# A change to a kernel

A Trainium2 kernel in Tile for eight cores. Each change is traced through the code before it is run; then its result is given, and at the end why.

## The reference

~~~python
import numpy as np
import jax
import jax.numpy as jnp
def _softmax(x, axis=-1):
    return jax.nn.softmax(x, axis=axis)
def _gelu(x):
    return jax.nn.gelu(x, approximate=True)
def _silu(x):
    return jax.nn.silu(x)
def _sigmoid(x):
    return jax.nn.sigmoid(x)
def _layernorm(x, axis=-1, eps=1e-05):
    m = jnp.mean(x, axis=axis, keepdims=True)
    v = jnp.var(x, axis=axis, keepdims=True)
    return (x - m) / jnp.sqrt(v + eps)
def _scatter_add(tgt, idx, src, axis=0):
    return tgt.at[idx].add(src)
def _segment_sum(src, seg, n):
    return jax.ops.segment_sum(src, seg, n)
kernel_name = 'mk_sandwich_d1_jaxref_r8_5de0bf'
def setup_float32(seed: int=0):
    np.random.seed(seed)
    _w = jnp.asarray
    def _L0_attn_setup():
        import jax, jax.numpy as jnp
        import numpy as np
        H = 16
        D = 64
        E = 128
        NEG_INF = float('-inf')
        def _layer_norm(x, g, b, eps=1e-05):
            mu = jnp.mean(x, axis=-1, keepdims=True)
            var = jnp.mean(jnp.square(x - mu), axis=-1, keepdims=True)
            return (x - mu) * jax.lax.rsqrt(var + eps) * g + b
        key = jax.random.key(0)
        ks = jax.random.split(key, 10)
        B, S = (2, 256)
        sc_in = 1.0 / np.sqrt(E)
        sc_h = 1.0 / np.sqrt(H * D)
        return {'x': jax.random.normal(ks[0], (B, S, E), jnp.float32), 'ln_g': jnp.ones((E,), jnp.float32), 'ln_b': jnp.zeros((E,), jnp.float32), 'wq': jax.random.uniform(ks[1], (E, H * D), jnp.float32, -sc_in, sc_in), 'bq': jnp.zeros((H * D,), jnp.float32), 'wk': jax.random.uniform(ks[2], (E, H * D), jnp.float32, -sc_in, sc_in), 'bk': jnp.zeros((H * D,), jnp.float32), 'wv': jax.random.uniform(ks[3], (E, H * D), jnp.float32, -sc_in, sc_in), 'bv': jnp.zeros((H * D,), jnp.float32), 'w0': jax.random.uniform(ks[4], (H * D, E), jnp.float32, -sc_h, sc_h), 'b0': jnp.zeros((E,), jnp.float32)}
    _L0_attn_in = _L0_attn_setup()
    def _L0_ffn_setup():
        import jax, jax.numpy as jnp
        import numpy as np
        B, L, H = (32, 64, 128)
        E, R, TOP_K = (8, 16, 2)
        def _gates(cls, router_w):
            logits = jnp.einsum('bh,eh->be', cls, router_w)
            top_vals, top_idx = jax.lax.top_k(logits, TOP_K)
            mask = jnp.full_like(logits, -jnp.inf)
            rows = jnp.arange(logits.shape[0])[:, None]
            mask = mask.at[rows, top_idx].set(top_vals)
            return jax.nn.softmax(mask, axis=1)
        key = jax.random.key(0)
        k1, k2, k3, k4 = jax.random.split(key, 4)
        x = jax.random.normal(k1, (B, L, H), dtype=jnp.float32)
        router_w = jax.random.normal(k2, (E, H), dtype=jnp.float32) * 0.02
        lora_down = jax.random.normal(k3, (E, R, H), dtype=jnp.float32) * (1.0 / np.sqrt(H))
        lora_up = jax.random.normal(k4, (E, H, R), dtype=jnp.float32) * (1.0 / np.sqrt(R))
        return {'x': x, 'router_w': router_w, 'lora_down': lora_down, 'lora_up': lora_up}
    _L0_ffn_in = _L0_ffn_setup()
    _d = {'L0_attn_x': _L0_attn_in['x'], 'L0_attn_ln_g': _L0_attn_in['ln_g'], 'L0_attn_ln_b': _L0_attn_in['ln_b'], 'L0_attn_wq': _L0_attn_in['wq'], 'L0_attn_bq': _L0_attn_in['bq'], 'L0_attn_wk': _L0_attn_in['wk'], 'L0_attn_bk': _L0_attn_in['bk'], 'L0_attn_wv': _L0_attn_in['wv'], 'L0_attn_bv': _L0_attn_in['bv'], 'L0_attn_w0': _L0_attn_in['w0'], 'L0_attn_b0': _L0_attn_in['b0'], 'L0_ffn_router_w': _L0_ffn_in['router_w'], 'L0_ffn_lora_down': _L0_ffn_in['lora_down'], 'L0_ffn_lora_up': _L0_ffn_in['lora_up']}
    _x0 = _d['L0_attn_x']
    _d['L0_attn_x'] = jax.random.normal(jax.random.fold_in(jax.random.key(0), 1), (4, 1024, 128), dtype=_x0.dtype)
    del _x0
    return _d
def reference_float32(L0_attn_x, L0_attn_ln_g, L0_attn_ln_b, L0_attn_wq, L0_attn_bq, L0_attn_wk, L0_attn_bk, L0_attn_wv, L0_attn_bv, L0_attn_w0, L0_attn_b0, L0_ffn_router_w, L0_ffn_lora_down, L0_ffn_lora_up):
    def _L0_attn_ref(x, ln_g, ln_b, wq, bq, wk, bk, wv, bv, w0, b0):
        import jax, jax.numpy as jnp
        import numpy as np
        H = 16
        D = 64
        E = 128
        NEG_INF = float('-inf')
        def _layer_norm(x, g, b, eps=1e-05):
            mu = jnp.mean(x, axis=-1, keepdims=True)
            var = jnp.mean(jnp.square(x - mu), axis=-1, keepdims=True)
            return (x - mu) * jax.lax.rsqrt(var + eps) * g + b
        B, S, _ = x.shape
        residual = x
        xn = _layer_norm(x, ln_g, ln_b)
        q = (xn @ wq + bq).reshape(B, S, H, D).transpose(0, 2, 1, 3)
        k = (xn @ wk + bk).reshape(B, S, H, D).transpose(0, 2, 1, 3)
        v = (xn @ wv + bv).reshape(B, S, H, D).transpose(0, 2, 1, 3)
        scores = jnp.einsum('bhqd,bhkd->bhqk', q, k) / jnp.sqrt(jnp.float32(D))
        mask = jnp.tril(jnp.ones((S, S), bool), k=-1)
        scores = jnp.where(mask, NEG_INF, scores)
        a = jax.nn.softmax(scores, axis=-1)
        h = jnp.einsum('bhqk,bhkd->bhqd', a, v)
        h = h.transpose(0, 2, 1, 3).reshape(B, S, H * D)
        return h @ w0 + b0 + residual
    def _L0_ffn_ref(x, router_w, lora_down, lora_up):
        import jax, jax.numpy as jnp
        import numpy as np
        B, L, H = (32, 64, 128)
        E, R, TOP_K = (8, 16, 2)
        def _gates(cls, router_w):
            logits = jnp.einsum('bh,eh->be', cls, router_w)
            top_vals, top_idx = jax.lax.top_k(logits, TOP_K)
            mask = jnp.full_like(logits, -jnp.inf)
            rows = jnp.arange(logits.shape[0])[:, None]
            mask = mask.at[rows, top_idx].set(top_vals)
            return jax.nn.softmax(mask, axis=1)
        gates = _gates(x[:, 0, :], router_w)
        down = jnp.einsum('blh,erh->bler', x, lora_down)
        weighted = jnp.einsum('bler,ehr,be->blh', down, lora_up, gates)
        return x + weighted
    x = L0_attn_x
    x = x + _layernorm(_L0_attn_ref(_layernorm(x, axis=-1), L0_attn_ln_g, L0_attn_ln_b, L0_attn_wq, L0_attn_bq, L0_attn_wk, L0_attn_bk, L0_attn_wv, L0_attn_bv, L0_attn_w0, L0_attn_b0), axis=-1)
    x = x + _layernorm(_L0_ffn_ref(_layernorm(x, axis=-1), L0_ffn_router_w, L0_ffn_lora_down, L0_ffn_lora_up), axis=-1)
    return x
_drawn_inputs = setup_float32
def setup_float32(seed=0):
    import zlib
    import numpy as np
    out = dict(_drawn_inputs(seed))
    spreads = {'L0_attn_ln_g': (1.0, 0.6),
     'L0_attn_ln_b': (0.0, 0.325),
     'L0_attn_bq': (0.0, 0.8),
     'L0_attn_bk': (0.0, 2.0),
     'L0_attn_bv': (0.0, 0.28),
     'L0_attn_b0': (0.0, 0.1)}
    factors = {'L0_attn_wq': 7.414, 'L0_attn_wk': 7.365}
    for name, (base, spread) in spreads.items():
        noise = np.random.default_rng([zlib.crc32(name.encode()), seed]).standard_normal(out[name].shape)
        drawn = base * np.exp(spread * noise) if base else spread * noise
        out[name] = jnp.asarray(drawn.astype(out[name].dtype))
    for name, factor in factors.items():
        out[name] = (out[name] * factor).astype(out[name].dtype)
    return out
def setup_inputs():
    return {k: jnp.asarray(v).astype(jnp.bfloat16) for k, v in setup_float32(0).items()}
def reference(**inputs):
    out = reference_float32(**{k: v.astype(jnp.float32) for k, v in inputs.items()})
    return jax.tree.map(lambda v: v.astype(jnp.bfloat16), out)
~~~

## The kernel

This version passes the check below. Parts that the changes do not touch are left out, as marked.

~~~python
import concourse.bass as bass
import concourse.tile as tile
from concourse import mybir
from concourse.dve_ops import TENSOR_TENSOR_REDUCE_ADD_MIN
from concourse.kernels.custom_comms.operand import get_peer_info
from concourse.libnrt import PhysicalAddress
from concourse.replica_groups import logical_to_physical_core_id
BF = mybir.dt.bfloat16
F32 = mybir.dt.float32
U32 = mybir.dt.uint32
ALU = mybir.AluOpType
ACT = mybir.ActivationFunctionType
X = mybir.AxisListType.X
ET = mybir.EngineType
GROUPS = [list(range(8))]
EPS = 1e-5
NB = 8
NS = 4
NT = 3
ORDER = (7, 6, 0, 1, 2, 3, 4, 5)
def input_shard_spec():
    return {
        "L0_attn_x": (("core_a", "core_b"), None, None),
        "L0_attn_wq": (None, "hbm"),
        "L0_attn_wk": (None, "hbm"),
        "L0_attn_wv": (None, "hbm"),
        "L0_attn_bq": ("hbm",),
        "L0_attn_bk": ("hbm",),
    }
def _peer(arm, rank):
    phys = logical_to_physical_core_id(arm.logical - arm.logical % 8 + rank, arm.node_id_4)
    info = get_peer_info(arm.pa, PhysicalAddress.from_phys(phys, node_id=arm.node_id_4))
    return info.peer_pid, info.peer_routing_id, info.peer_dma_mask
def _engines_between(arm, src, dst):
    base = arm.logical - arm.logical % 8
    a, b = (PhysicalAddress.from_phys(logical_to_physical_core_id(base + r, arm.node_id_4), node_id=arm.node_id_4)
            for r in (src, dst))
    return bin(get_peer_info(a, b).peer_dma_mask).count("1")
class Clock:
    def __init__(self):
        self.pe = self.dve = self.act = self.pool = 0.0
        self.s = [0.0] * NS
        self.si = 0
        self.tp = [0.0] * NT
        self.ti = 0
        self.o = 0.0
    def misc(self, until):
        self.s[self.si] = until
        self.si = (self.si + 1) % NS
    def on(self, eng, ns, after=0.0):
        t = max(getattr(self, eng), self.pe, after) + ns
        setattr(self, eng, t)
        return t
def kernel(tc, ins, outs):
# ... lines 55 to 57 left out
    def col(d):
        return d[:].rearrange("(c p) -> p c", p=128)
    import contextlib
    es = contextlib.ExitStack()
    with es:
        cp = es.enter_context(tc.sbuf_pool(name="const", bufs=1))
# ... lines 64 to 66 left out
        ps_s = es.enter_context(tc.psum_pool(name="ps_s", bufs=NS))
        ps_t = es.enter_context(tc.psum_pool(name="ps_t", bufs=NT))
        ps_o = es.enter_context(tc.psum_pool(name="ps_o", bufs=1))
        snd = [cp.tile([128, 2, 128], BF, name=f"snd{t}") for t in range(4)]
        rcv = [cp.tile([128, 128], BF, name=f"rcv{t}") for t in range(4)]
        gb = [cp.tile([128, 8, 128], BF, name=f"gb{t}") for t in range(4)]
        weffs = cp.tile([128, 128], BF, name="weffs")
        weffr = cp.tile([128, 2, 128], BF, name="weffr")
        x_sb = cp.tile([128, NB, 128], BF, name="x_sb")
        xv = x_d[0].rearrange("(t p) e -> p t e", p=128)
        wq = cp.tile([128, 512], BF, name="wq")
        wk = cp.tile([128, 512], BF, name="wk")
        wv = cp.tile([128, 512], BF, name="wv")
        small = cp.tile([128, 18], BF, name="small")
        w0 = cp.tile([128, 8, 128], BF, name="w0")
        b0b = cp.tile([128, 128], BF, name="b0b")
        x_own = cp.tile([128, 4, 128], BF, name="x_own")
        rw = cp.tile([8, 128], BF, name="rw")
        ld = cp.tile([128, 128], BF, name="ld")
        lu = cp.tile([128, 8, 16], BF, name="lu")
# ... lines 87 to 94 left out
        nc.scalar.dma_start(out=small[:, 6:10], in_=col(ins["L0_attn_bk"]))
        nc.sync.dma_start(out=wv[:], in_=ins["L0_attn_wv"][:, :])
        ident = cp.tile([128, 128], BF, name="ident")
        mask = cp.tile([128, 1024], BF, name="mask")
        maskT = cp.tile([128, 128], BF, name="maskT")
        emask = cp.tile([128, 8], F32, name="emask")
        epst = cp.tile([128, 2], F32, name="epst")
        kb = cp.tile([128, 4, 1024], BF, name="kb")
        qT = cp.tile([128, 4, 1024], BF, name="qT")
        kT = cp.tile([128, 4, 1024], BF, name="kT")
        qa = cp.tile([128, 4, 1024], BF, name="qa")
        ka = cp.tile([128, 4, 1024], BF, name="ka")
        va = cp.tile([128, NB, 8, 65], BF, name="va")
        smallf = cp.tile([128, 10], F32, name="smallf")
        ONES = 0x3F803F80
        nc.vector.memset(mask[:, 512:1024], 0.0)
        nc.vector.memset(ident[:], 0.0)
        nc.vector.memset(epst[:, 0:1], EPS)
        nc.vector.memset(epst[:, 1:2], EPS * EPS)
        mhalf = cp.tile([128, 4], F32, name="mhalf")
        nc.vector.memset(mhalf[:], -0.5)
        nc.vector.memset(mask[:, 0:512], 0.0)
        nc.vector.memset(maskT[:], 0.0)
        nc.vector.memset(qa[64:128].rearrange("p c n -> p (c n)").bitcast(U32), 0)
        nc.gpsimd.affine_select(out=ident[:], in_=ident[:], compare_op=ALU.not_equal, fill=1.0,
                                base=0, pattern=[[-1, 128]], channel_multiplier=1)
        nc.gpsimd.affine_select(out=mask[:, 0:128], in_=mask[:, 0:128], compare_op=ALU.is_ge, fill=-1e30,
                                base=0, pattern=[[1, 128]], channel_multiplier=-1)
        nc.gpsimd.affine_select(out=maskT[:], in_=maskT[:], compare_op=ALU.is_ge, fill=-1e30,
                                base=0, pattern=[[-1, 128]], channel_multiplier=1)
        nc.gpsimd.memset(kb[0:64].rearrange("p c n -> p (c n)").bitcast(U32), 0)
        nc.gpsimd.memset(ka[64:128].rearrange("p c n -> p (c n)").bitcast(U32), 0)
        nc.gpsimd.memset(va[:, :, :, 64:65], 1.0)
        nc.gpsimd.memset(emask[:], 1.0)
        nc.gpsimd.affine_select(out=emask[:], in_=emask[:], compare_op=ALU.is_ge, fill=0.0,
                                base=0, pattern=[[-16, 8]], channel_multiplier=1)
        nc.gpsimd.affine_select(out=emask[:], in_=emask[:], compare_op=ALU.is_ge, fill=0.0,
                                base=15, pattern=[[16, 8]], channel_multiplier=-1)
        nc.gpsimd.tensor_copy(out=smallf[:, 0:2], in_=small[:, 0:2])
        nc.gpsimd.tensor_copy(out=smallf[:, 2:10], in_=small[:, 2:10])
        nc.gpsimd.memset(ka[64:65].rearrange("p c n -> p (c n)").bitcast(U32), ONES)
        nc.gpsimd.memset(kb[0:1].rearrange("p c n -> p (c n)").bitcast(U32), ONES)
        nmbs = [cp.tile([128, 2, 128], BF, name=f"nmb{k}") for k in range(3)]
        for t in nmbs:
            nc.gpsimd.memset(t[:].rearrange("p h c -> p (h c)").bitcast(U32), 0)
        mv = cp.tile([128, NB, 2], F32, name="mv")
        lnv = cp.tile([128, NB], F32, name="lnv")
        rs = cp.tile([128, NB], F32, name="rs")
        zn = cp.tile([128, NB, 128], BF, name="zn")
        xnT = cp.tile([128, NB * 128], BF, name="xnT")
        xhb = cp.tile([128, 4, 128], F32, name="xhb")
        mvo = cp.tile([128, 4, 2], F32, name="mvo")
        xc = cp.tile([128, 4, 128], F32, name="xc")
        own = cp.tile([128, 4, 128], F32, name="own")
        w0o = cp.tile([128, 4, 128], BF, name="w0o")
        weff = cp.tile([128, 128], BF, name="weff")
        rwT = cp.tile([128, 8], BF, name="rwT")
        luT = cp.tile([128, 128], BF, name="luT")
# ... lines 153 to 155 left out
        warm = ps_s.tile([128, 512], F32, name="warm", tag="s")
        for _ in range(11):
            nc.tensor.matmul(warm[:], lhsT=mask[:, 512:640], rhs=mask[:, 512:1024], start=True, stop=True)
        def ln_stats(hh):
            ts = range(hh * 4, hh * 4 + 4)
            sts = []
            for t in ts:
                st = wp.tile([128, 6], F32, name="st", bufs=4)
                nc.vector.bn_stats(out=st[:], in_=x_sb[:, t])
                sts.append(st)
            for t, st in zip(ts, sts):
                nc.vector.bn_aggr(out=mv[:, t], in_=st[:])
            tsl = slice(hh * 4, hh * 4 + 4)
            nc.scalar.activation(out=lnv[:, tsl], in_=mv[:, tsl, 1], func=ACT.Ln, bias=epst[:, 1:2], scale=1.0 + EPS)
            nc.scalar.activation(out=rs[:, tsl], in_=lnv[:, tsl], func=ACT.Exp, scale=-0.5)
        def ln_apply(hh):
            pT = ps_s.tile([128, 4, 128], BF, name="pT", tag="s")
            for t in range(hh * 4, hh * 4 + 4):
                nc.vector.tensor_scalar(out=zn[:, t], in0=x_sb[:, t], scalar1=mv[:, t, 0:1], scalar2=rs[:, t:t + 1],
                                        op0=ALU.subtract, op1=ALU.mult)
                nc.tensor.transpose(pT[:, t - hh * 4], zn[:, t], ident[:])
                if hh == 1:
                    nc.tensor.matmul(warm[:, 0:192], lhsT=mask[:, 512:640], rhs=mask[:, 512:704], start=True, stop=True)
            if hh == 1:
                for _ in range(2):
                    nc.tensor.matmul(warm[:], lhsT=mask[:, 512:640], rhs=mask[:, 512:1024], start=True, stop=True)
            nc.scalar.activation(out=xnT[:, hh * 512:(hh + 1) * 512], in_=pT[:].rearrange("p t e -> p (t e)"),
                                 func=ACT.Identity, scale=smallf[:, 0:1], bias=smallf[:, 1:2])
        m = Clock()
        done = set()
        def less_busy():
            return "act" if m.act <= m.dve + 100 else "dve"
        def copy(out, in_, c_dve, c_act):
            eng = less_busy()
            (nc.scalar.copy if eng == "act" else nc.vector.tensor_copy)(out=out, in_=in_)
            t = m.on(eng, c_act if eng == "act" else c_dve, m.pe + 60)
            m.misc(t)
            return t
        def evac(eng, out, in_, bias):
            if eng == "act":
                nc.scalar.activation(out=out, in_=in_, func=ACT.Identity, bias=bias)
            else:
                nc.vector.tensor_scalar(out=out, in0=in_, scalar1=bias, scalar2=None, op0=ALU.add)
        def proj_qk(c, n):
            sl = slice(n * 512, (n + 1) * 512)
            for w, dst, b in ((wq, qT, 2), (wk, kT, 6)):
                p = ps_s.tile([128, 512], F32, name="pqk", tag="s")
                nc.tensor.matmul(p[:], lhsT=w[:, c * 128:(c + 1) * 128], rhs=xnT[:, sl], start=True, stop=True)
                m.pe = max(m.pe, m.s[m.si]) + 266
                eng = less_busy()
                evac(eng, dst[:, c, sl], p[:], smallf[:, b + c:b + 1 + c])
                m.s[m.si] = m.on(eng, 571 if eng == "act" else 658)
                m.si = (m.si + 1) % NS
            if c % 2:
                cs = slice(c - 1, c + 1)
                nc.sync.dma_start(out=ka[0:64, cs, sl], in_=kT[0:64, cs, sl])
                nc.sync.dma_start(out=kb[64:128, cs, sl], in_=kT[64:128, cs, sl])
                nc.sync.dma_start(out=qa[0:64, cs, sl], in_=qT[0:64, cs, sl])
            done.add(("qk", c, n))
        def proj_v(j):
            p = ps_t.tile([128, 512], F32, name="pv", tag="tp")
            nc.tensor.matmul(p[:], lhsT=xnT[:, j * 128:(j + 1) * 128], rhs=wv[:], start=True, stop=True)
            m.pe = max(m.pe, m.tp[m.ti]) + 266
            eng = less_busy()
            (nc.scalar.copy if eng == "act" else nc.vector.tensor_copy)(
                out=va[:, j, :, 0:64], in_=p[:].rearrange("p (h d) -> p h d", h=8))
            m.tp[m.ti] = m.on(eng, 478 if eng == "act" else 598)
            m.ti = (m.ti + 1) % NT
            done.add(("v", j))
        nmb = {}
        nm1 = {}
        left = {}
        fin = []
        fin_done = set()
        ready = {}
        def visit(i, pair):
            w = (NB - i) * 128
            if i not in nmb:
                nmb[i] = nmbs[len(nmb) % 3]
                nm1[i] = wp.tile([128, 2, 4], F32, name="nm1") if w > 512 else None
            if not state.get("tiled"):
                m.pe += 110
            segs = []
            sps = [ps_s.tile([128, 512], F32, name="sp", tag="s") for _ in pair]
            m.pe = max(m.pe, m.s[m.si], m.s[(m.si + 1) % NS])
            o = 0
            for k in range(len(pair[0])):
                for sp, bank in zip(sps, pair):
                    c, hh, s, n = bank[k]
                    rows = slice(hh * 64, hh * 64 + 64)
                    nc.tensor.matmul(sp[:, o:o + n], lhsT=qT[rows, c, i * 128:(i + 1) * 128],
                                     rhs=kT[rows, c, i * 128 + s:i * 128 + s + n], start=True, stop=True)
                    segs.append((sp[:, o:o + n], bank[k]))
                m.pe += n * 0.513 + 4
                o += n
            for bank in pair:
                for (_, _, _, n) in bank:
                    m.on("dve", n * 1.04 + 78, m.pe + 100)
                m.s[m.si] = m.dve + 80
                m.si = (m.si + 1) % NS
            state["tiled"] = m.pe
            for sp, (c, hh, s, n) in segs:
                k = hh * 2 + c % 2
                last = s + n == w
                junk = jp.tile([128, 512], BF, name="junk")
                nc.vector.custom_op(TENSOR_TENSOR_REDUCE_ADD_MIN, out=junk[:, 0:n], in0=sp,
                                    in1=mask[:, s:s + n], s0=3e38 if s == 0 else nm1[i][:, c // 2, k:k + 1], s1=-1.0,
                                    accum_out=(nmb if last else nm1)[i][:, c // 2, k:k + 1])
                if last:
                    left[i, c // 2] = left.get((i, c // 2), 4) - 1
                    if not left[i, c // 2]:
                        fin.append((m.dve + 500, i, c // 2))
        def finish_max(i, hf):
            fin_done.add((i, hf))
            isl = slice(i * 128, (i + 1) * 128)
            cs = slice(hf * 2, hf * 2 + 2)
            pm = ps_s.tile([128, 128], BF, name="pm", tag="s")
            nc.tensor.transpose(pm[:], nmb[i][:, hf], ident[:])
            m.pe += 70
            ready[i, hf] = m.pe + 1e5
            yield m.pe + 150
            nmr = wp.tile([4, 128], BF, name="nmr")
            copy(nmr[:], pm[0:4, :], 131, 158)
            nc.sync.dma_start(out=qa[64:65, cs, isl], in_=nmr[0:2])
            nc.sync.dma_start(out=qT[0:1, cs, isl], in_=nmr[2:4])
            ready[i, hf] = m.s[m.si - 1] + 3200
        hT = {}
        ho = {}
        state = {"o": None}
        def st_exp(i, blocks):
            isl = slice(i * 128, (i + 1) * 128)
            in_s = not a_q and m.s[m.si] < m.tp[m.ti]
            tp = (ps_s if in_s else ps_t).tile([128, 4, 128], F32, name="tp", tag="s" if in_s else "tp")
            m.pe = max(m.pe, m.s[m.si] if in_s else m.tp[m.ti])
            for k, (c, hh, j) in enumerate(blocks):
                kk, qq, K = (ka, qa, 128) if hh == 0 else (kb, qT, 128)
                if j == i:
                    nc.tensor.matmul(tp[:, k], lhsT=ident[:], rhs=maskT[:], start=True, stop=False)
                    m.pe += 69
                nc.tensor.matmul(tp[:, k], lhsT=kk[0:K, c, j * 128:(j + 1) * 128], rhs=qq[0:K, c, isl],
                                 start=j != i, stop=True)
                m.pe += 69
            pt = ptp.tile([128, 4, 128], BF, name="pt")
# ... lines 299 to 302 left out
            else:
                m.tp[m.ti] = free
                m.ti = (m.ti + 1) % NT
            return pt, m.act + 300
        def av(i, blocks, pt):
            for k, (c, hh, j) in enumerate(blocks):
                h = c * 2 + hh
                hx = h % 4
                if hx == 0 and j == i:
                    state["o"] = ps_o.tile([128, 4, 65], F32, name="op")
                    m.pe = max(m.pe, m.o)
                op = state["o"]
                nc.tensor.matmul(op[:, hx], lhsT=pt[:, k], rhs=va[:, j, h], start=j == i, stop=j == NB - 1)
                m.pe += 36
                if hx == 3 and j == NB - 1:
                    gens.append([norm(i, h // 4, op), 0.0])
                    step(gens[-1])
        def norm(i, g, op):
            if g == 0:
                ho[i] = wp.tile([128, 512], BF, name="ho")
            hov = ho[i][:, g * 256:(g + 1) * 256].rearrange("p (h d) -> p h d", h=4)
            rz = wp.tile([128, 4], F32, name="rz")
# ... lines 325 to 330 left out
            else:
                oe = wp.tile([128, 4, 65], F32, name="oe")
# ... lines 333 to 344 left out
        gens = []
        def step(g):
            try:
                g[1] = next(g[0])
            except StopIteration:
                gens.remove(g)
        def out_proj(t, bb, po):
            for c in range(4):
                nc.tensor.matmul(po[:, bb], lhsT=hT[t][:, bb, c], rhs=w0o[:, c], start=c == 0, stop=c == 3)
            m.pe += 4 * 69
        def tail(i):
            t = i // 2
            first = t not in hT
            if first:
                hT[t] = wp.tile([128, 2, 4, 128], BF, name="hT")
            last = i == ORDER[-1]
            if last:
                po = ps_s.tile([128, 2, 128], F32, name="po", tag="s")
                out_proj(t, 1 - i % 2, po)
                m.misc(m.pe + 1e4)
            ph = ps_s.tile([128, 4, 128], BF, name="ph", tag="s")
# ... lines 366 to 382 left out
            else:
                po = ps_s.tile([128, 2, 128], F32, name="po", tag="s")
# ... lines 385 to 406 left out
        def rsqrt(out, var):
            nc.gpsimd.tensor_scalar(out=out, in0=var, scalar1=EPS, scalar2=None, op0=ALU.add)
            nc.gpsimd.tensor_tensor(out=out, in0=out, in1=mhalf[:, 0:out.shape[1]], op=ALU.pow)
        def sum_sq(in_, name):
            sq = wp.tile([128, 128], BF, name="sq", bufs=4)
            ss = wp.tile([128, 1], F32, name=name, bufs=4)
            nc.scalar.activation(out=sq[:], in_=in_, func=ACT.Square, accum_out=ss[:])
            return ss
        def rstd(ss, bias, name):
            r = wp.tile([128, 1], F32, name=name, bufs=4)
            nc.scalar.activation(out=r[:], in_=ss[:], func=ACT.Ln, bias=bias, scale=1.0 / 128)
            nc.scalar.activation(out=r[:], in_=r[:], func=ACT.Exp, scale=-0.5)
            return r
        def post(t):
            e, en, c_tt = (nc.vector, "dve", 202) if not a_q else (nc.gpsimd, "pool", 381)
            y = wp.tile([128, 128], F32, name="y", bufs=4)
# ... lines 423 to 426 left out
            xb = wp.tile([128, 128], BF, name="xb", bufs=4)
            x1 = wp.tile([128, 128], F32, name="x1", bufs=4)
# ... lines 429 to 432 left out
            pz = ps_s.tile([128, 128], BF, name="pz", tag="s")
# ... lines 434 to 436 left out
            eb = wp.tile([128, 1], F32, name="eb", bufs=4)
# ... lines 438 to 440 left out
            xT = wp.tile([128, 128], BF, name="xT", bufs=4)
            yield copy(xT[:], pz[:], 131, 158) + 100
            if t == 0:
                z = wp.tile([128, 128], BF, name="z")
# ... lines 445 to 448 left out
                pz = ps_s.tile([128, 128], BF, name="pz", tag="s")
# ... lines 450 to 452 left out
                zT = wp.tile([128, 128], BF, name="zT")
# ... lines 454 to 457 left out
            pf = ps_s.tile([128, 128], F32, name="pf", tag="s")
# ... lines 459 to 462 left out
            if a_q or b_q:
                f = wp.tile([128, 128], F32, name="f", bufs=4)
# ... lines 465 to 482 left out
        def store(t):
            ov = out_d[:, :, :].rearrange("b (t h p) e -> t h p b e", h=2, p=128)[t]
            for arm in tc.SwitchCoreId([ET.SP], n=128):
                if arm.logical % 8 == 0:
                    for h in range(2):
                        nc.sync.dma_start(out=ov[h], in_=gb[t][:].rearrange("p (b h) e -> h p b e", h=2)[h])
        def prep_late():
            nc.sync.dma_start(out=w0[:], in_=ins["L0_attn_w0"][:, :].rearrange("(c p) e -> p c e", p=128))
            nc.sync.dma_start(out=small[:, 10:18], in_=col(ins["L0_attn_bv"]))
            nc.sync.dma_start(out=b0b[:], in_=ins["L0_attn_b0"][:].partition_broadcast(128))
            half_s = nc.sync.snap(nc.sync.partition_id() % 2)
            nc.sync.dma_start(out=x_own[:], in_=x_d[0].rearrange("(t h p) e -> h p t e", h=2, p=128)[bass.ds(half_s, 1)]
                              .rearrange("o p t e -> (o p) t e"))
            nc.sync.dma_start(out=rw[:], in_=ins["L0_ffn_router_w"][:, :])
            nc.sync.dma_start(out=ld[:], in_=ins["L0_ffn_lora_down"][:, :, :].rearrange("e r h -> (e r) h"))
            nc.sync.dma_start(out=lu[:], in_=ins["L0_ffn_lora_up"][:, :, :].rearrange("e h r -> h e r"))
            yield m.pe + 7000
            bvb = cp.tile([128, 8, 128], BF, name="bvb")
            ro = cp.tile([128, 4], F32, name="ro")
            nc.vector.tensor_copy(out=mvo[:], in_=mv[:].rearrange("p (t h) s -> p t h s", h=2)[:, :, bass.ds(half_v, 1)]
                                  .rearrange("p t o s -> p t (o s)"))
            rsqrt(ro[:], mvo[:, :, 1])
            nc.gpsimd.tensor_copy(out=bvb[:], in_=small[:, 10:18].unsqueeze(2).to_broadcast([128, 8, 128]))
            nc.vector.tensor_copy(out=w0o[:], in_=w0[:, bass.ds(half_v * 4, 4)])
            mw = cp.tile([128, 6], F32, name="mw")
            nc.vector.tensor_reduce(out=mw[:, 0:4], in_=w0o[:], axis=X, op=ALU.add)
            nc.gpsimd.tensor_scalar(out=mw[:, 0:4], in0=mw[:, 0:4], scalar1=1.0 / 128, scalar2=None, op0=ALU.mult)
            nc.gpsimd.tensor_tensor(out=w0o[:], in0=w0o[:], in1=mw[:, 0:4].unsqueeze(2).to_broadcast([128, 4, 128]),
                                    op=ALU.subtract)
            nc.gpsimd.tensor_tensor(out=xc[:], in0=x_own[:], in1=mvo[:, :, 0:1].to_broadcast([128, 4, 128]),
                                    op=ALU.subtract)
            m.on("pool", 5000)
            m.on("dve", 900)
            yield m.pool + 200
            pb = ps_s.tile([128, 128], F32, name="pb", tag="s")
            for c in range(8):
                nc.tensor.matmul(pb[:], lhsT=bvb[:, c], rhs=w0[:, c], start=c == 0, stop=c == 7)
            m.pe += 8 * 69
            yield m.pe + 150
            bias = cp.tile([128, 128], F32, name="bias")
            nc.vector.tensor_tensor(out=bias[:], in0=pb[:], in1=b0b[:], op=ALU.add)
            m.misc(m.on("dve", 202))
            yield m.dve + 100
            nc.vector.tensor_reduce(out=mw[:, 4:5], in_=bias[:], axis=X, op=ALU.add)
            nc.gpsimd.tensor_scalar(out=mw[:, 5:6], in0=mw[:, 4:5], scalar1=-1.0 / 128, scalar2=None, op0=ALU.mult)
            nc.gpsimd.tensor_scalar(out=bias[:], in0=bias[:], scalar1=mw[:, 5:6], scalar2=None, op0=ALU.add)
            for s in (i // 2 for i in ORDER[::2]):
                nc.gpsimd.tensor_scalar(out=xhb[:, s], in0=xc[:, s], scalar1=ro[:, s:s + 1], scalar2=None, op0=ALU.mult)
                nc.gpsimd.tensor_tensor(out=xhb[:, s], in0=xhb[:, s], in1=bias[:], op=ALU.add)
            m.on("dve", 202)
            m.on("pool", 4000, m.dve)
            yield m.pe + 300
            prw = ps_s.tile([128, 136], BF, name="prw", tag="s")
            nc.tensor.transpose(prw[:, 0:8], rw[:], ident[0:8, 0:8])
            nc.tensor.transpose(prw[:, 8:136], lu[:].rearrange("p e r -> p (e r)"), ident[:])
            m.pe += 140
            yield m.pe + 150
            luf = cp.tile([128, 128], F32, name="luf")
            nc.scalar.copy(out=rwT[:], in_=prw[:, 0:8])
            nc.scalar.activation(out=luf[:], in_=prw[:, 8:136], func=ACT.Identity, accum_out=mw[:, 4:5])
            m.misc(m.on("act", 300))
            nc.gpsimd.tensor_scalar(out=mw[:, 5:6], in0=mw[:, 4:5], scalar1=-1.0 / 128, scalar2=None, op0=ALU.mult)
            nc.gpsimd.tensor_scalar(out=luT[:], in0=luf[:], scalar1=mw[:, 5:6], scalar2=None, op0=ALU.add)
        def gates(zT0):
            z0b = cp.tile([128, 128], BF, name="z0b")
            nc.gpsimd.tensor_copy(out=z0b[:], in_=zT0[:, 0:1].to_broadcast([128, 128]))
            yield m.on("pool", 200) + 100
            plg = ps_s.tile([128, 8], F32, name="plg", tag="s")
            nc.tensor.matmul(plg[:], lhsT=z0b[:], rhs=rwT[:], start=True, stop=True)
            lg = cp.tile([128, 8], F32, name="lg")
            nc.vector.tensor_copy(out=lg[:], in_=plg[:])
            top = cp.tile([128, 8], F32, name="top")
            nc.vector.max(out=top[:], in_=lg[:])
            neg = cp.tile([128, 1], F32, name="neg")
            nc.gpsimd.tensor_scalar(out=neg[:], in0=top[:, 0:1], scalar1=-1.0, scalar2=None, op0=ALU.mult)
            sel = cp.tile([128, 8], F32, name="sel")
# ... lines 559 to 561 left out
            ex = cp.tile([128, 8], F32, name="ex")
# ... lines 563 to 565 left out
            em = cp.tile([128, 8], F32, name="em")
            nc.gpsimd.tensor_tensor(out=em[:], in0=ex[:], in1=emask[:], op=ALU.mult)
            yield m.on("pool", 400) + 100
            zs = cp.tile([128, 3], F32, name="zs")
# ... lines 570 to 573 left out
            ldg = cp.tile([128, 128], BF, name="ldg")
# ... lines 575 to 577 left out
            pw = ps_s.tile([128, 128], F32, name="pw", tag="s")
# ... lines 579 to 587 left out
            nc.vector.tensor_copy(out=weff[:], in_=weffr[:, bass.ds(half_v, 1)].rearrange("p o e -> p (o e)"))
            state["weff"] = True
            yield m.on("dve", 200) + 100
        def a_visits(i):
            w = (NB - i) * 128
            if w > 768:
                return [[[[(c, hh, s, min(512, w - s))] for hh in range(2)] for s in range(0, w, 512)] for c in range(4)]
            vis = [[[[(c, hh, 0, min(512, w))] for hh in range(2)] for c in cs] for cs in ((0, 1), (2, 3))] if w > 256 else []
            if w > 512 or w <= 256:
                s = 512 if w > 512 else 0
                per = 512 // (w - s)
                vis.append([[[(c, hh, s, w - s) for c in range(c0, min(4, c0 + per))] for hh in range(2)]
                            for c0 in range(0, 4, per)])
            return vis
        a_q = [(i, pair) for i in ORDER for v in a_visits(i) for pair in v]
        b_q = []
        for i in ORDER:
            blocks = [(c, hh, j) for c in range(4) for hh in range(2) for j in range(i, NB)]
            b_q += [(i, blocks[k:k + 4]) for k in range(0, len(blocks), 4)]
        c_q = [("qk", 0, 0), ("qk", 1, 0), ("v", 7), ("v", 6), ("qk", 2, 0), ("qk", 3, 0)]
        c_q += [("v", j) for j in range(5, -1, -1)]
        av_q = []
        def a_start():
            i, v = a_q[0]
            n = 0 if i < 4 else 1
            if any(("qk", sg[0], k) not in done for bk in v for sg in bk for k in {n, 1}):
                return None
            return max(m.pe, m.s[m.si], m.s[(m.si + 1) % NS])
        def b_start():
            i, blocks = b_q[0]
            hf = max(c for (c, _, _) in blocks) // 2
            if (i, hf) not in fin_done or len(av_q) >= 4:
                return None
            return max(m.pe, m.tp[m.ti] if a_q else min(m.tp[m.ti], m.s[m.si]), ready[i, hf])
        ln_stats(1)
        ln_apply(1)
        ln_stats(0)
        m.act = m.pe = m.dve = m.pool = 8000.0
        m.dve += 1100
        proj_qk(0, 1)
        for c in range(1, 4):
            proj_qk(c, 1)
        ln_apply(0)
        m.dve += 1000
        m.act += 700
        m.pe += 300
        late = prep_late()
        gens.append([late, next(late)])
        while a_q or b_q or c_q or av_q or fin:
# ... lines 637 to 648 left out
            if av_q and all(("v", j) in done for (_, _, j) in av_q[0][2]):
                cand.append((max(m.pe, av_q[0][0]), 0, "v"))
            if a_q and (t := a_start()) is not None:
                cand.append((t, -2 if m.dve - m.pe < 700 else 0.5 if state.get("tiled") else 3, "a"))
            if b_q and (t := b_start()) is not None:
                cand.append((t, -1 if m.act - m.pe < 900 else 2 if m.act - m.pe < 1400 else 4, "b"))
            if c_q:
                cand.append((max(m.pe, m.s[m.si], min(m.act, m.dve) - 600), 5, "c"))
            wait = [f[0] for f in fin] + [g[1] for g in gens]
            if not cand:
                m.pe = max(m.pe, min(wait))
                continue
            t, _, k = min(cand, key=lambda q: (max(q[0], m.pe + 60), q[1]))
            if wait and min(wait) < t:
                m.pe = max(m.pe, min(wait))
                continue
            if k != "a" and state.get("tiled"):
                state["tiled"] = None
                m.pe += 110
            if k == "a":
                i, v = a_q.pop(0)
                visit(i, v)
            elif k == "b":
# ... lines 672 to 679 left out
            else:
                it = c_q.pop(0)
                (proj_qk if it[0] == "qk" else proj_v)(*it[1:])
        while gens:
            g = gens[-1] if state.get("first") else min(gens, key=lambda g: g[1])
            m.pe = max(m.pe, g[1])
            step(g)
# ... lines 687 to 689 left out
~~~

## The check

Each version is built for the chip and then run in the instruction-level simulator with its race detector on. The run must end, and the outputs must be finite and agree with the reference within bounds. A version can fail by a data race, a semaphore race, a deadlock, NaN or inf, wrong values, a read of memory that it has not written, or a refusal by the build. The simulator fills memory that was never written with NaN and refuses most reads of bytes that still belong to an earlier tile. Tile gives a tile its slot at its first write; tiles of one tag take their slots in the order in which the code first writes them, while other ready work may be reordered; a deadlock over slots is found when the kernel is built.

## Change 1, to the kernel above

~~~diff
--- before.py
+++ after.py
@@ -17,7 +17,7 @@
 NB = 8
 NS = 4
 NT = 3
-ORDER = (7, 6, 0, 1, 2, 3, 4, 5)
+ORDER = (4, 5, 0, 1, 2, 3, 6, 7)
 def input_shard_spec():
     return {
         "L0_attn_x": (("core_a", "core_b"), None, None),
@@ -96,17 +96,15 @@
         nc.sync.dma_start(out=wv[:], in_=ins["L0_attn_wv"][:, :])
         ident = cp.tile([128, 128], BF, name="ident")
         mask = cp.tile([128, 1024], BF, name="mask")
-        maskT = cp.tile([128, 128], BF, name="maskT")
         emask = cp.tile([128, 8], F32, name="emask")
         epst = cp.tile([128, 2], F32, name="epst")
-        kb = cp.tile([128, 4, 1024], BF, name="kb")
         qT = cp.tile([128, 4, 1024], BF, name="qT")
         kT = cp.tile([128, 4, 1024], BF, name="kT")
-        qa = cp.tile([128, 4, 1024], BF, name="qa")
-        ka = cp.tile([128, 4, 1024], BF, name="ka")
+        qab = cp.tile([65, 8, 1024], BF, name="qab")
+        kab = cp.tile([65, 8, 1024], BF, name="kab")
+        orow = cp.tile([8, 1024], BF, name="orow")
         va = cp.tile([128, NB, 8, 65], BF, name="va")
         smallf = cp.tile([128, 10], F32, name="smallf")
-        ONES = 0x3F803F80
         nc.vector.memset(mask[:, 512:1024], 0.0)
         nc.vector.memset(ident[:], 0.0)
         nc.vector.memset(epst[:, 0:1], EPS)
@@ -114,16 +112,13 @@
         mhalf = cp.tile([128, 4], F32, name="mhalf")
         nc.vector.memset(mhalf[:], -0.5)
         nc.vector.memset(mask[:, 0:512], 0.0)
-        nc.vector.memset(maskT[:], 0.0)
-        nc.vector.memset(qa[64:128].rearrange("p c n -> p (c n)").bitcast(U32), 0)
+        zrow = cp.tile([8, 1024], BF, name="zrow")
+        nc.vector.memset(zrow[:].bitcast(U32), 0)
         nc.gpsimd.affine_select(out=ident[:], in_=ident[:], compare_op=ALU.not_equal, fill=1.0,
                                 base=0, pattern=[[-1, 128]], channel_multiplier=1)
         nc.gpsimd.affine_select(out=mask[:, 0:128], in_=mask[:, 0:128], compare_op=ALU.is_ge, fill=-1e30,
                                 base=0, pattern=[[1, 128]], channel_multiplier=-1)
-        nc.gpsimd.affine_select(out=maskT[:], in_=maskT[:], compare_op=ALU.is_ge, fill=-1e30,
-                                base=0, pattern=[[-1, 128]], channel_multiplier=1)
-        nc.gpsimd.memset(kb[0:64].rearrange("p c n -> p (c n)").bitcast(U32), 0)
-        nc.gpsimd.memset(ka[64:128].rearrange("p c n -> p (c n)").bitcast(U32), 0)
+        nc.gpsimd.memset(orow[:].bitcast(U32), 0x3F803F80)
         nc.gpsimd.memset(va[:, :, :, 64:65], 1.0)
         nc.gpsimd.memset(emask[:], 1.0)
         nc.gpsimd.affine_select(out=emask[:], in_=emask[:], compare_op=ALU.is_ge, fill=0.0,
@@ -132,8 +127,8 @@
                                 base=15, pattern=[[16, 8]], channel_multiplier=-1)
         nc.gpsimd.tensor_copy(out=smallf[:, 0:2], in_=small[:, 0:2])
         nc.gpsimd.tensor_copy(out=smallf[:, 2:10], in_=small[:, 2:10])
-        nc.gpsimd.memset(ka[64:65].rearrange("p c n -> p (c n)").bitcast(U32), ONES)
-        nc.gpsimd.memset(kb[0:1].rearrange("p c n -> p (c n)").bitcast(U32), ONES)
+        nc.scalar.dma_start(out=kab[64:65], in_=orow[:])
+        nc.scalar.dma_start(out=qab[64:65], in_=zrow[:])
         nmbs = [cp.tile([128, 2, 128], BF, name=f"nmb{k}") for k in range(3)]
         for t in nmbs:
             nc.gpsimd.memset(t[:].rearrange("p h c -> p (h c)").bitcast(U32), 0)
@@ -182,7 +177,9 @@
             nc.scalar.activation(out=xnT[:, hh * 512:(hh + 1) * 512], in_=pT[:].rearrange("p t e -> p (t e)"),
                                  func=ACT.Identity, scale=smallf[:, 0:1], bias=smallf[:, 1:2])
         m = Clock()
-        done = set()
+        done = {}
+        def head(c, hh):
+            return c // 2 * 4 + hh * 2 + c % 2
         def less_busy():
             return "act" if m.act <= m.dve + 100 else "dve"
         def copy(out, in_, c_dve, c_act):
@@ -208,10 +205,13 @@
                 m.si = (m.si + 1) % NS
             if c % 2:
                 cs = slice(c - 1, c + 1)
-                nc.sync.dma_start(out=ka[0:64, cs, sl], in_=kT[0:64, cs, sl])
-                nc.sync.dma_start(out=kb[64:128, cs, sl], in_=kT[64:128, cs, sl])
-                nc.sync.dma_start(out=qa[0:64, cs, sl], in_=qT[0:64, cs, sl])
-            done.add(("qk", c, n))
+                for hh in range(2):
+                    hd = slice(head(c - 1, hh), head(c - 1, hh) + 2)
+                    rows = slice(hh * 64, hh * 64 + 64)
+                    nc.sync.dma_start(out=kab[0:64, hd, sl], in_=kT[rows, cs, sl])
+                    nc.sync.dma_start(out=qab[0:64, hd, sl], in_=qT[rows, cs, sl])
+                done["by head", c // 2, n] = max(m.act, m.dve) + 3500
+            done["qk", c, n] = max(m.act, m.dve) + 60
         def proj_v(j):
             p = ps_t.tile([128, 512], F32, name="pv", tag="tp")
             nc.tensor.matmul(p[:], lhsT=xnT[:, j * 128:(j + 1) * 128], rhs=wv[:], start=True, stop=True)
@@ -221,39 +221,40 @@
                 out=va[:, j, :, 0:64], in_=p[:].rearrange("p (h d) -> p h d", h=8))
             m.tp[m.ti] = m.on(eng, 478 if eng == "act" else 598)
             m.ti = (m.ti + 1) % NT
-            done.add(("v", j))
+            done["v", j] = m.tp[m.ti - 1]
         nmb = {}
         nm1 = {}
         left = {}
         fin = []
         fin_done = set()
         ready = {}
-        def visit(i, pair):
+        def visit(i, banks):
             w = (NB - i) * 128
             if i not in nmb:
                 nmb[i] = nmbs[len(nmb) % 3]
                 nm1[i] = wp.tile([128, 2, 4], F32, name="nm1") if w > 512 else None
-            if not state.get("tiled"):
-                m.pe += 110
+            tiled = len(banks) == 2
             segs = []
-            sps = [ps_s.tile([128, 512], F32, name="sp", tag="s") for _ in pair]
-            m.pe = max(m.pe, m.s[m.si], m.s[(m.si + 1) % NS])
+            sps = [ps_s.tile([128, 512], F32, name="sp", tag="s") for _ in banks]
+            m.pe = max(m.pe, m.s[m.si], m.s[(m.si + len(banks) - 1) % NS]) + (220 if tiled else 0)
             o = 0
-            for k in range(len(pair[0])):
-                for sp, bank in zip(sps, pair):
+            for k in range(len(banks[0])):
+                for sp, bank in zip(sps, banks):
                     c, hh, s, n = bank[k]
-                    rows = slice(hh * 64, hh * 64 + 64)
-                    nc.tensor.matmul(sp[:, o:o + n], lhsT=qT[rows, c, i * 128:(i + 1) * 128],
-                                     rhs=kT[rows, c, i * 128 + s:i * 128 + s + n], start=True, stop=True)
+                    q, ks = slice(i * 128, (i + 1) * 128), slice(i * 128 + s, i * 128 + s + n)
+                    if tiled:
+                        rows = slice(hh * 64, hh * 64 + 64)
+                        nc.tensor.matmul(sp[:, o:o + n], lhsT=qT[rows, c, q], rhs=kT[rows, c, ks], start=True, stop=True)
+                    else:
+                        nc.tensor.matmul(sp[:, o:o + n], lhsT=qab[:, head(c, hh), q], rhs=kab[:, head(c, hh), ks], start=True, stop=True)
                     segs.append((sp[:, o:o + n], bank[k]))
-                m.pe += n * 0.513 + 4
+                m.pe += n * (0.513 if tiled else 0.417) + 13
                 o += n
-            for bank in pair:
+            for bank in banks:
                 for (_, _, _, n) in bank:
                     m.on("dve", n * 1.04 + 78, m.pe + 100)
                 m.s[m.si] = m.dve + 80
                 m.si = (m.si + 1) % NS
-            state["tiled"] = m.pe
             for sp, (c, hh, s, n) in segs:
                 k = hh * 2 + c % 2
                 last = s + n == w
@@ -268,7 +269,6 @@
         def finish_max(i, hf):
             fin_done.add((i, hf))
             isl = slice(i * 128, (i + 1) * 128)
-            cs = slice(hf * 2, hf * 2 + 2)
             pm = ps_s.tile([128, 128], BF, name="pm", tag="s")
             nc.tensor.transpose(pm[:], nmb[i][:, hf], ident[:])
             m.pe += 70
@@ -276,9 +276,8 @@
             yield m.pe + 150
             nmr = wp.tile([4, 128], BF, name="nmr")
             copy(nmr[:], pm[0:4, :], 131, 158)
-            nc.sync.dma_start(out=qa[64:65, cs, isl], in_=nmr[0:2])
-            nc.sync.dma_start(out=qT[0:1, cs, isl], in_=nmr[2:4])
-            ready[i, hf] = m.s[m.si - 1] + 3200
+            nc.sync.dma_start(out=qab[64:65, 4 * hf:4 * hf + 4, isl], in_=nmr[:])
+            ready[i, hf] = m.s[m.si - 1] + 2600
         hT = {}
         ho = {}
         state = {"o": None}
@@ -288,12 +287,8 @@
             tp = (ps_s if in_s else ps_t).tile([128, 4, 128], F32, name="tp", tag="s" if in_s else "tp")
             m.pe = max(m.pe, m.s[m.si] if in_s else m.tp[m.ti])
             for k, (c, hh, j) in enumerate(blocks):
-                kk, qq, K = (ka, qa, 128) if hh == 0 else (kb, qT, 128)
-                if j == i:
-                    nc.tensor.matmul(tp[:, k], lhsT=ident[:], rhs=maskT[:], start=True, stop=False)
-                    m.pe += 69
-                nc.tensor.matmul(tp[:, k], lhsT=kk[0:K, c, j * 128:(j + 1) * 128], rhs=qq[0:K, c, isl],
-                                 start=j != i, stop=True)
+                nc.tensor.matmul(tp[:, k], lhsT=kab[:, head(c, hh), j * 128:(j + 1) * 128], rhs=qab[:, head(c, hh), isl],
+                                 start=True, stop=True)
                 m.pe += 69
             pt = ptp.tile([128, 4, 128], BF, name="pt")
             nc.scalar.activation(out=pt[:], in_=tp[:], func=ACT.Exp, scale=0.125)
@@ -303,7 +298,13 @@
             else:
                 m.tp[m.ti] = free
                 m.ti = (m.ti + 1) % NT
-            return pt, m.act + 300
+            at = m.act
+            for k, (c, hh, j) in enumerate(blocks):
+                if j == i:
+                    nc.gpsimd.affine_select(out=pt[:, k], in_=pt[:, k], compare_op=ALU.is_ge, fill=0.0,
+                                            base=0, pattern=[[-1, 128]], channel_multiplier=1)
+                    at = m.on("pool", 250, at + 60)
+            return pt, at + 300
         def av(i, blocks, pt):
             for k, (c, hh, j) in enumerate(blocks):
                 h = c * 2 + hh
@@ -588,51 +589,48 @@
             nc.vector.tensor_copy(out=weff[:], in_=weffr[:, bass.ds(half_v, 1)].rearrange("p o e -> p (o e)"))
             state["weff"] = True
             yield m.on("dve", 200) + 100
-        def a_visits(i):
+        def a_visits(i, tiled):
             w = (NB - i) * 128
-            if w > 768:
-                return [[[[(c, hh, s, min(512, w - s))] for hh in range(2)] for s in range(0, w, 512)] for c in range(4)]
-            vis = [[[[(c, hh, 0, min(512, w))] for hh in range(2)] for c in cs] for cs in ((0, 1), (2, 3))] if w > 256 else []
-            if w > 512 or w <= 256:
-                s = 512 if w > 512 else 0
-                per = 512 // (w - s)
-                vis.append([[[(c, hh, s, w - s) for c in range(c0, min(4, c0 + per))] for hh in range(2)]
-                            for c0 in range(0, 4, per)])
+            if tiled:
+                assert w <= 512
+                per = 512 // w
+                return [[[(c, hh, 0, w) for c in range(c0, min(4, c0 + per))] for hh in range(2)] for c0 in range(0, 4, per)]
+            vis = []
+            for hf in range(2):
+                segs = [(c, hh, s, min(512, w - s)) for s in range(0, w, 512) for c in (2 * hf, 2 * hf + 1) for hh in range(2)]
+                while segs:
+                    per = 512 // segs[0][3]
+                    n = len([sg for sg in segs[:per] if sg[3] == segs[0][3]])
+                    vis.append([segs[:n]])
+                    segs = segs[n:]
             return vis
-        a_q = [(i, pair) for i in ORDER for v in a_visits(i) for pair in v]
+        a_q = [(i, v) for i in ORDER for v in a_visits(i, i in ORDER[:1])]
         b_q = []
         for i in ORDER:
             blocks = [(c, hh, j) for c in range(4) for hh in range(2) for j in range(i, NB)]
             b_q += [(i, blocks[k:k + 4]) for k in range(0, len(blocks), 4)]
-        c_q = [("qk", 0, 0), ("qk", 1, 0), ("v", 7), ("v", 6), ("qk", 2, 0), ("qk", 3, 0)]
-        c_q += [("v", j) for j in range(5, -1, -1)]
+        c_q = [("qk", c, 1) for c in range(4)] + [("ln",)] + [("qk", 0, 0), ("qk", 1, 0), ("v", 7), ("v", 6), ("v", 5),
+                                                             ("v", 4), ("qk", 2, 0), ("qk", 3, 0)]
+        c_q += [("v", j) for j in range(3, -1, -1)]
         av_q = []
         def a_start():
             i, v = a_q[0]
-            n = 0 if i < 4 else 1
-            if any(("qk", sg[0], k) not in done for bk in v for sg in bk for k in {n, 1}):
+            kind = "qk" if len(v) == 2 else "by head"
+            need = {(kind, sg[0] // (1 if kind == "qk" else 2), n) for bk in v for sg in bk for n in {0 if i < 4 else 1, 1}}
+            if not need <= done.keys():
                 return None
-            return max(m.pe, m.s[m.si], m.s[(m.si + 1) % NS])
+            return max([m.pe, m.s[m.si], m.s[(m.si + len(v) - 1) % NS]] + [done[k] for k in need])
         def b_start():
             i, blocks = b_q[0]
             hf = max(c for (c, _, _) in blocks) // 2
             if (i, hf) not in fin_done or len(av_q) >= 4:
                 return None
-            return max(m.pe, m.tp[m.ti] if a_q else min(m.tp[m.ti], m.s[m.si]), ready[i, hf])
+            need = {("by head", c // 2, 0 if i < 4 else 1) for (c, _, _) in blocks}
+            return max([m.pe, m.tp[m.ti] if a_q else min(m.tp[m.ti], m.s[m.si]), ready[i, hf]] + [done[k] for k in need])
         ln_stats(1)
         ln_apply(1)
         ln_stats(0)
         m.act = m.pe = m.dve = m.pool = 8000.0
-        m.dve += 1100
-        proj_qk(0, 1)
-        for c in range(1, 4):
-            proj_qk(c, 1)
-        ln_apply(0)
-        m.dve += 1000
-        m.act += 700
-        m.pe += 300
-        late = prep_late()
-        gens.append([late, next(late)])
         while a_q or b_q or c_q or av_q or fin:
             assert m.pe < 1e6
             for f in list(fin):
@@ -649,9 +647,9 @@
             if av_q and all(("v", j) in done for (_, _, j) in av_q[0][2]):
                 cand.append((max(m.pe, av_q[0][0]), 0, "v"))
             if a_q and (t := a_start()) is not None:
-                cand.append((t, -2 if m.dve - m.pe < 700 else 0.5 if state.get("tiled") else 3, "a"))
+                cand.append((t, 1 if m.dve - m.pe < 800 else 3, "a"))
             if b_q and (t := b_start()) is not None:
-                cand.append((t, -1 if m.act - m.pe < 900 else 2 if m.act - m.pe < 1400 else 4, "b"))
+                cand.append((t, 2 if m.act - m.pe < 1200 else 4, "b"))
             if c_q:
                 cand.append((max(m.pe, m.s[m.si], min(m.act, m.dve) - 600), 5, "c"))
             wait = [f[0] for f in fin] + [g[1] for g in gens]
@@ -662,9 +660,6 @@
             if wait and min(wait) < t:
                 m.pe = max(m.pe, min(wait))
                 continue
-            if k != "a" and state.get("tiled"):
-                state["tiled"] = None
-                m.pe += 110
             if k == "a":
                 i, v = a_q.pop(0)
                 visit(i, v)
@@ -679,7 +674,16 @@
                 av(i, blocks, pt)
             else:
                 it = c_q.pop(0)
-                (proj_qk if it[0] == "qk" else proj_v)(*it[1:])
+                if it[0] == "ln":
+                    ln_apply(0)
+                    t = m.on("dve", 900)
+                    m.on("act", 670, t + 300)
+                    m.s[m.si] = m.act
+                    m.si = (m.si + 1) % NS
+                    late = prep_late()
+                    gens.append([late, next(late)])
+                else:
+                    (proj_qk if it[0] == "qk" else proj_v)(*it[1:])
         while gens:
             g = gens[-1] if state.get("first") else min(gens, key=lambda g: g[1])
             m.pe = max(m.pe, g[1])
~~~

### Trace

1. The hunks in order.
 - ORDER becomes (4,5,0,1,2,3,6,7).
 - `maskT`, `ka`, `kb`, `qa` leave. `qab`/`kab` [65,8,1024], `orow` [8,1024] and `zrow` [8,1024] arrive, the last two memset on GpSimd and VectorE.
 - The two constant rows go by scalar DMA into partition 64 of `kab`/`qab`.
 - `done` becomes a dict, and `head(c,hh)` is new.
 - `proj_qk` copies by head through sync DMAs.
 - `visit` takes one or two banks of tag "s", tiled or over 65 rows.
 - `finish_max` writes one DMA into `qab[64:65]`.
 - `st_exp` drops the mask matmul and zeroes masked entries of `pt` after Exp, on GpSimd.
 - `a_visits`, `c_q`, `a_start`, `b_start` and the start of the loop change. `ln_apply(0)` and `prep_late` now run inside the loop.

2. ORDER. The pairs give t = 2, 0, 1, 3. `ORDER[::2]` is 4,0,2,6, so `xhb` is filled for s = 2,0,1,3, all four. `ORDER[-1]` is 7, and `1 - i % 2` is 0, the same parity as the old last entry 5. Most of `tail`, `norm`, `post` and `gates` is left out, so no finding rests there.

3. Space. The removed tiles are 3 x 8192 + 256 bytes per partition. The added ones are 2 x 16384 + 2 x 2048. Growth is about 12 KiB. The printed const tiles sum to well below half of the 208 KiB that the Trainium skill's SBUF page gives as usable, so the sum is skipped.

4. Who writes `kab` and `qab` rows 0..63? At c = 1, `head(0,0)` = 0 gives heads 0,1 from kT[0:64, 0:2], and `head(0,1)` = 2 gives heads 2,3 from rows 64..127. At c = 3, heads 4,5 and 6,7 follow. With n = 0 and 1, both column halves are covered. Head 3 is then c = 1, hh = 1, and `head(1,1)` = 0+2+1 = 3. This agrees.

5. Row 64. `orow` has 8 x 1024 values for `kab[64:65]`, [1,8,1024], the same count in the same order. 0x3F803F80 is two bf16 ones. `zrow` is zero and fills `qab` row 64. All 65 rows are written before the first matmul in code order, and Tile makes the waits across queues. Partition 64 is reached through dim 0 with a single row, so the rule on later dims is kept.

6. Can the maximum row enter a maximum pass? A by-head visit contracts 65 rows, so row 64 must still be zero for (i, hf). The only later writer is `qab[64:65, 4*hf:4*hf+4, isl]`. It follows `left[i, hf]` reaching 0, which needs all four last segments of that half. `a_visits` lists half 0 entirely before half 1, and half 1 uses heads 4..7. Heads 0..3 at this i are not read by a maximum matmul again. The tiled i = 4 reads `qT`/`kT`. No overlap.

7. Order of the maxima. `nmb` column k is hh*2 + c%2. After the transpose, row k goes to head 4*hf + k, which is `head(c,hh)`. Correct. `nmr[:]` is [4,128] against [1,4,128], equal counts.

8. Visits by number.
 - i = 4: w = 512, per = 1, four visits of two banks, each matmul filling its own bank, so the two row tiles never share one.
 - i = 0: w = 1024, s = 0 then 512, one head per visit. `nm1` is written at s = 0 for all four heads before s = 512 reads it.
 - i = 3: per half, four visits of 512, then one bank holding four segments of 128 at offsets 0,128,256,384.
 - i = 7: w = 128, per = 4, one bank per half.
 In a shared bank each matmul has start=True and none accumulates, so clearing written-bits costs nothing.

9. Reuse of `nmbs` modulo 3: the sequence 4,5,0,1,2,3,6,7 takes slots 0,1,2,0,1,2,0,1. Slot 0 passes from 4 to 1 after all visits of 5 and 0. A `fin` entry is due 500 ns after the modelled maximum, and the loop serves due waits before later candidates. Closed.

10. Is there a KeyError or an early read in `b_start`? It indexes `done["by head", ...]` without a membership test. For i = 4 the maxima need only "qk" keys, but half hf is finished only after c = 2hf+1 was projected, and that call set the by-head key. Each half gives 4(8-i) blocks, divisible by four, so no group crosses halves. For i < 4 the n = 1 copies were required by the maximum pass. Closed.

11. Late setup. "ln" stands fifth in `c_q`, ahead of every n = 0 projection and every v. `av` of row 4 needs v 4..7, which follow it. `prep_late` starts about four projections later than before, yet the first output pair now has 7 key blocks instead of 3. The deciding lines of `tail` are left out; nothing printed shows an early read of `w0o`.

12. The mask. `pt[:, k]` has keys on partitions and queries on the free axis. The select keeps p - q >= 0, key >= query, as the reference does. GpSimd works on SBUF here and never on PSUM. A diagonal mask of 0 after Exp gives the right weight, provided that Exp is harmless on masked entries. Is it?

13. The subtracted maximum covers allowed keys only: `mask[:, 0:128]` adds -1e30 where key < query. Before, `ident` x `maskT` put -1e30 into the same PSUM entries, so Exp saw a huge negative number. Now Exp sees 0.125*(masked score - allowed maximum), which can be positive.
 - Weight std for q is 7.414*0.0884/1.732 = 0.378. The normalised input, scaled by `ln_g` with spread 0.6, has rms near 1.47 over 128 terms, so q and k entries have std near 6.3.
 - A dot product over 64 has std near 8*6.3*6.3 = 318, or 40 after 0.125.
 - For query 1023 only key 1023 is allowed. The difference to each of 127 masked keys has std near 56. fp32 Exp overflows above 88.7, about 1.6 sigma, so some 6 percent of 127 entries, about 7 per head, overflow. Nearby late queries do the same.

14. Does anything cap it? The activation has only `scale=0.125`; the shift comes from row 64. The ScalarE page of the Trainium skill describes a saturation range, but no finite cap for Exp. bf16 has the same range as fp32, so `pt` holds inf in block i = 7, k with j = 7. The following `affine_select` replaces these with 0 if it truly selects, so the final output could stay finite; the inf exists in between, written by ScalarE.

15. Weighing. Layout, row 64, segment order, bank use and readiness keys close. The first fault is the overflow in the diagonal Exp, a property of the data and met on every schedule, since the maximum excludes masked keys. An inf on the way counts as a failure of finiteness. The remaining doubt is whether an inf that the next instruction overwrites is objected to. If not, the riskiest access is `qab` row 64, closed by the half-by-half order of `a_visits`. The forecast is inf on the way.

Verdict before the run: it produces NaN or inf (chance of passing: 30 in 100).

### Result

The version produced NaN or inf.

~~~text
concourse.bass_interp.WorkerFailure: Worker process crashed during simulation: 7 (exit code 1)
Worker 7 raised bass_rust.NonfiniteError: dt.float32@tp_1537_set:[[512, 128], [1, 512]]_acted has 1 nonfinite elements, 0.00152587890625%
~~~

## Trying a fix

Steps 13 and 14 found this: worker 7 reports 1 nonfinite value in the activated float32 `tp_1537_set`, of 128 x 512, so 0.0015 percent. Masked diagonal scores need an upper bound before Exp. Clamping only those blocks keeps the dropped mask matmul dropped and allowed scores intact.

~~~diff
--- before.py
+++ after.py
@@ -291,4 +291,7 @@
                                  start=True, stop=True)
                 m.pe += 69
+            for k, (c, hh, j) in enumerate(blocks):
+                if j == i:
+                    nc.vector.tensor_scalar(out=tp[:, k], in0=tp[:, k], scalar1=600.0, scalar2=None, op0=ALU.min)
             pt = ptp.tile([128, 4, 128], BF, name="pt")
             nc.scalar.activation(out=pt[:], in_=tp[:], func=ACT.Exp, scale=0.125)
~~~

Exp now sees at most 0.125 x 600 = 75, about 3.7e32, finite in fp32 and bf16, and `affine_select` still writes 0 there. Allowed entries lie near or below zero, so none is clamped. VectorE writes fp32 words in PSUM, and no tile is added. The clamp is one more use of `tp`, which Tile orders between matmul and Exp. A fault in later stages, hidden so far, is the main risk. Chance of passing: 80 in 100.

The patched version passed the check.

The check passes, which confirms that the bound before Exp cures the overflow; the patched version was not run on a chip. The mask matmul stays dropped and the later select stays. By the code the clamp changes no weight that `av` reads, because the select writes 0 over every clamped entry; what it removes is the inf on the way. What it gives up is a VectorE pass over PSUM for each diagonal block, which Exp must now wait for. The limit 600.0 was the single value tried. The printed lines show no other unbounded Exp of this kind.

## Why change 1 failed

The deciding rule comes from the message: the simulator refuses a nonfinite result of an activation, even one that a later instruction would overwrite. Before the change, the matmul with `lhsT=ident[:], rhs=maskT[:]` kept masked diagonal entries near -1e30 in PSUM, so Exp gave 0 there. The `affine_select` with `fill=0.0` acts on `pt` only after `nc.scalar.activation`, too late to protect it.

On a chip only the checker objects: by the code every masked `pt` entry is replaced with 0 before `av` reads it, an inf among them. How the chip's select treats an inf is not run.

The trace in hindsight. Steps 13 and 14 decided it, and the arithmetic of step 13 recounts.

Step 11 is false: "prep_late starts about four projections later than before". Four `proj_qk` calls, for c = 0..3 with n = 1, preceded it before, and the same four entries precede `("ln",)` in `c_q`; the projection count is unchanged.

Step 3 overstates its margin: the printed const tiles, the added ones included, sum to about 100 KiB per partition, just under half of 208 KiB (104 KiB) and not "well below" it. The growth of about 12 KiB is right.

Step 14 places the inf in "block i = 7", the last row of ORDER. The message names no row, and its single element fits an earlier row's tile at least as well.

Step 9 rests partly on left-out loop lines, step 11 partly on `tail`. The result settles step 15's doubt: an inf that Exp writes is still refused, even if it is overwritten later. The patched version keeps the layout, row 64 and visit order that the trace examined, and passes.

To carry over. When a causal mask moves from before Exp to after it and the subtracted maximum covers only allowed entries, compute how far a masked score can exceed that maximum, since Exp still evaluates it and the check refuses an inf that Exp gives even if it is overwritten later.
